# A change to a kernel

A Trainium2 kernel in raw Bass. Each change is traced through the code before it is run; then its result is given, and at the end why.

## The inputs

From the reference program:

~~~python
kernel_name = 'mk_gnn_ffn_d1_gnn_r8_d37eb0'
~~~

The reference program's inputs, by name, type and shape:

~~~text
x: float32 [6250, 256]
src: int32 [100000]
dst: int32 [100000]
L0_gnn_W1: float32 [512, 256]
L0_gnn_g1: float32 [512]
L0_gnn_b1: float32 [512]
L0_gnn_W2: float32 [256, 512]
L0_gnn_g2: float32 [256]
L0_gnn_b2: float32 [256]
L0_ffn_W1: float32 [256, 1024]
L0_ffn_b1: float32 [1024]
L0_ffn_Wg: float32 [1024, 8]
L0_ffn_bg: float32 [8]
L0_ffn_Wd: float32 [8, 1024, 256]
L0_ffn_bd: float32 [8, 256]
~~~

## The kernel

This version passes the check below. Parts that the changes do not touch are left out, as marked.

~~~python
from contextlib import ExitStack
import concourse.bass as bass
from concourse import mybir
F32, F16, I32, F32R = mybir.dt.float32, mybir.dt.float16, mybir.dt.int32, mybir.dt.float32r
I16, U8 = mybir.dt.int16, mybir.dt.uint8
ACT = mybir.ActivationFunctionType
ALU = mybir.AluOpType
AX = mybir.AxisListType
P = 128
N, C, IC, HID, NEXP, NE = 6250, 256, 512, 1024, 8, 100000
EPS = 1e-5
NT = -(-N // P)
NP_ = NT * P
LAST = N - (NT - 1) * P
KC, KI, KH = C // P, IC // P, HID // P
WIN = 5
NW = N // WIN
SB = 250
NSB = N // SB
KEYS = WIN * NT
DENSE = (28, 30)
LAG = (3, 1)
NADJ = max(DENSE)
NG = NT - DENSE[0]
NBUILT = NT - NADJ
HALF = 64
WJ = -(-HALF // WIN)
WP = NADJ * P // HALF
WB = P // HALF * WJ
GPB = WB // 2
OHR = 6
TPG = 17
SLOTS = TPG * P
PARTS = (6, 6, 5)
PT = len(PARTS)
BT = max(PARTS)
GR = 6
AHEAD = 14
GOR = 4
XT = 16
ITEMS = NT + -(-NE // (XT * P))
NTE = -(-NE // P)
ROW = 8
NROWS = 12784
EPAD = 800 * P
FAR = 8191
EW = 1024
EROWS = EPAD // EW
FULL = NE // EW // 32 * 32
assert N <= FAR and FULL + 1 == NE // EW and NE % EW
T1SCALE = 2048.0
XSCALE = 2048.0
HR = 4
XITEMS = -(-NT // 2)
W1ITEMS = KC * HID // 512
WDITEMS = NEXP * KH // 2
NABS = KH * NEXP // 2
NITEM = NABS + XITEMS + W1ITEMS + WDITEMS
RAWR, PARTR = 4, 3
def gnn_ffn_kernel(nc, x, src, dst, w1t, g1, b1, w2t, g2, b2, fw1, fb1, fwg, fbg, fwd, fbd, out, upto=99):
    with ExitStack() as ctx:
        m = Names()
        m.sem = lambda name: ctx.enter_context(nc.semaphore(name))
        early = ctx.enter_context(ExitStack())
        m.early = []
        def short_sem(name):
            m.early.append(early.enter_context(nc.semaphore(name)))
            return m.early[-1]
        m.short_sem = short_sem
        middle = ctx.enter_context(ExitStack())
        m.middle = []
        def middle_sem(name):
            m.middle.append(middle.enter_context(nc.semaphore(name)))
            return m.middle[-1]
        m.middle_sem = middle_sem
        base = 16512
        def at(name, off, shape, dt):
            return nc.alloc_sbuf_tensor_at(name, shape, dt, offset=base + off)
        R1, R2, R3, R4, R5 = 0, 52224, 102400, 152576, 177664
        END = 229368 - base
        m.at = at
        m.r1, m.r2, m.r3, m.r4, m.r5 = R1, R2, R3, R4, R5
        m.x = at("x_sb", R2, [P, NT, C], F32)
        m.table1 = at("table1", R1, [P, NT, 2 * C], F16)
        m.table2 = at("table2", R2, [P, NT, 2 * C], F16)
        m.agg1 = at("agg1", R2, [P, KC, NP_], F32)
        m.agg2 = at("agg2", R1, [P, KC, NP_], F32)
        m.adj = at("adj", R3, [P, 3, P, NT], F16)
        m.grows = at("grows", R3 + 37632, [P, GR, BT, 2 * C], F16)
        m.tmp_g = at("tmp_g", R1 + 50176, [P, 2, C], F32)
        m.xrows = at("xrows", R3 + 37632, [P, XT, 2 * C], F16)
        m.oh_x = at("oh_x", R3 + 54016, [P, XT, P], F16)
        m.wd_at, m.rows_at = R1, R1 + 4 * NEXP * KH * C
        m.ff_at = m.rows_at + 50784
        m.ring_at = m.ff_at + 36864
# ... lines 96 to 103 stand in the diff
            return take(name, [P, *shape], dt)
        m.keyrem = small("keyrem", [2, WJ, WP], F32)
        m.gsrc = small("gsrc", [NG, TPG], I32)
        m.gloc = small("gloc", [NG, TPG], F32)
        m.id32 = small("id32", [P], F32)
        m.id16 = small("id16", [P], F16)
        m.iota_r = small("iota_r", [P], F16)
        m.iota_k = small("iota_k", [KEYS + 1], F16)
        m.ones = small("ones", [P], F32)
        m.disP = small("disP", [NT], F32)
        m.disA = small("disA", [NT], F32)
        m.dis2 = small("dis2", [NT], F32)
        m.mean = small("mean", [NT], F32)
        m.rstd = small("rstd", [NT], F32)
        m.levels = small("levels", [1], I32)
        m.bstart = small("bstart", [NT + 1], F32)
        m.bn_g1 = small("bn_g1", [KI], F32)
        m.bn_b1 = small("bn_b1", [KI], F32)
        m.bn_g2 = small("bn_g2", [KC], F32)
        m.bn_b2 = small("bn_b2", [KC], F32)
        m.aff_a1 = small("aff_a1", [KI], F32)
        m.aff_b1 = small("aff_b1", [KI], F32)
        m.scale2 = small("scale2", [1], F32)
        m.sc_col = small("sc_col", [8], F32)
        m.alpha = small("alpha", [KH], F32)
        m.beta = small("beta", [KH], F32)
        m.inv_g = small("inv_g", [1], F32)
        m.w1_scale = small("w1_scale", [1], F32)
        m.unscale = small("unscale", [1], F32)
        m.b1f = small("b1f", [KH], F32)
        m.gsum, m.bsum, m.hsum = small("gsum", [KH], F32), small("bsum", [KH], F32), small("hsum", [1], F32)
        spare = Place(m, R3 + 37632 + GR * BT * 4 * C)
        m.asum, m.pw_asum, m.pw_rb = spare("asum", [P, NABS], F32), spare("pw_asum", [P, KH], F32), spare("pw_rb", [P, KH], F32)
        m.pw_prod, m.pw_inv = spare("pw_prod", [P, KH], F32), spare("pw_inv", [P, KH], F32)
        m.pw_low, m.pw_one = spare("pw_low", [P, 1], F32), spare("pw_one", [1, 2], F32)
        assert spare.next <= R5
        m.reg_base = small("reg_base", [NEXP], F32)
        m.tile_row = small("tile_row", [64], I32)
        m.tile_exp = small("tile_exp", [64], I32)
        m.stats1 = small("stats1", [KI, NSB, 6], F32)
        m.stats2 = m.at("stats2", R5 + take.next - R5 - KI * NSB * 24, [P, KC, NT, 6], F32)
        m.work = take.next
        m.ps = ctx.enter_context(nc.psum_tensor("ps", [P, 8, 512], F32))
        m.src_pad = nc.dram_tensor("src_pad", [EPAD], I32, kind="Internal").ap()
        m.dst_pad = nc.dram_tensor("dst_pad", [EPAD], I32, kind="Internal").ap()
        m.packed = nc.dram_tensor("packed", [EPAD], I32, kind="Internal").ap()
        m.edge_rows = nc.dram_tensor("edge_rows", [NROWS, P], I32, kind="Internal").ap()
        m.xn_dram = nc.dram_tensor("xn_dram", [NP_, 2 * C], F16, kind="Internal").ap()
        m.w1_dram = nc.dram_tensor("w1_dram", [W1ITEMS, P, 2 * 512], F16, kind="Internal").ap()
        m.wd_dram = nc.dram_tensor("wd_dram", [WDITEMS, P, 2 * 512], F16, kind="Internal").ap()
        m.table_dram = nc.dram_tensor("table_dram", [NP_, 2 * C], F16, kind="Internal").ap()
        m.adj_dram = nc.dram_tensor("adj_dram", [NADJ, P, P, NT], F16, kind="Internal").ap()
        m.sorted_rows = nc.dram_tensor("sorted_rows", [(NEXP + 1) * REG, RW], F32, kind="Internal").ap()
        m.prob_dram = nc.dram_tensor("prob_dram", [NP_, 1], F32, kind="Internal").ap()
        m.s_chain, m.chained = m.sem("chain"), 0
        args = Names()
        args.x, args.src, args.dst, args.out = x, src, dst, out
        args.w1t, args.g1, args.b1, args.w2t, args.g2, args.b2 = w1t, g1, b1, w2t, g2, b2
        args.fw1, args.fb1, args.fwg, args.fbg, args.fwd, args.fbd = fw1, fb1, fwg, fbg, fwd, fbd
        m.agg = aggregate_tensors(m)
        m.w1_raw, m.s_w1raw = at("w1_raw", R3, [P, KC, IC], F32), m.middle_sem("d_raw")
        lead = prepare(nc, m, args)
        if upto < 2: return m
        aggregate(nc, m, args, 0, m.table1, m.agg1, m.disA, lead)
        if upto < 3: return m
        linear(nc, m, args)
        early.close()
        middle.close()
        if upto < 4: return m
        aggregate(nc, m, args, 1, m.table2, m.agg2, m.disP)
        if upto < 5: return m
        m.gw = gate_weights(m)
        finish_gnn(nc, m, args)
        if upto < 6: return m
        ffn(nc, m, args)
        return m
class Names:
    pass
class Place:
    def __init__(self, m, start):
# ... lines 184 to 200 left out
        last = dve.scalar_tensor_tensor(y, t, 1.5, y, ALU.add, ALU.mult)
# ... lines 202 to 206 left out
def prepare(nc, m, a):
# ... lines 208 to 216 left out
    at = lambda name, off, shape, dt: m.at(name, off, shape, dt)
    dst_i, src_i = at("dst_i", m.r1, [HP, EW], I32), at("src_i", m.r1 + 4096, [HP, EW], I32)
    words, low_i = at("words", m.r1 + 8192, [HP, EW], I32), at("low_i", m.r1 + 12288, [HP, EW], I32)
    oh_l, oh_h = at("oh_l", m.r1 + 16384, [HP, NH, P], F16), at("oh_h", m.r1 + 18432, [HP, NH, NT], F16)
    below = at("below", m.r1 + 19232, [HP, NH, NT], F16)
    near = at("near", m.r3 + 12544, [P, NT, P], I32)
    take = Place(m, m.r3 + 37632)
# ... lines 224 to 227 left out
    assert take.next <= m.r3 + 37632 + GR * BT * 4 * C
# ... lines 229 to 233 left out
    step, lastrow = take("step", [P, P], F32), take("lastrow", [1, P], F32)
# ... lines 235 to 264 left out
    def sync(sp):
# ... lines 266 to 277 left out
        sp.dma_start(m.edge_rows, bass.AP(m.packed.tensor, 0, [[ROW, NROWS], [1, P]])).then_inc(s_rows, 16)
# ... lines 279 to 322 left out
    def gpsimd(pool):
# ... lines 324 to 341 left out
        def gather(q):
            for i in range(*COUNTS[q]):
                pool.indirect_dma_start(near[:, i, :], None, m.packed.rearrange("(t p) -> t p", p=P),
                                        bass.IndirectOffsetOnAxis(ap=rowi[:, i:i + 1], axis=0)).then_inc(s_near[q], 16)
        for q in range(len(EARLY) + 1):
            gather(q)
        for mat in (m.id32, m.id16, step, lastrow):
# ... lines 349 to 357 left out
        for j in range(WJ):
            pool.indirect_dma_start(edges[:, j, :], None, m.edge_rows,
                                    bass.IndirectOffsetOnAxis(ap=wi8[:, j:j + 1], axis=0)).then_inc(s_edges, 16)
        for q in range(len(EARLY) + 1, len(COUNTS)):
            gather(q)
        pool.affine_select(out=step[:, :], in_=step[:, :], compare_op=ALU.not_equal, fill=-1.0,
# ... lines 364 to 371 left out
        pool.affine_select(out=step[:, :], in_=step[:, :], compare_op=ALU.not_equal, fill=1.0,
# ... lines 373 to 376 left out
        for c in range(NR):
            pool.indirect_dma_start(lrow[:, c, :], None, m.edge_rows,
                                    bass.IndirectOffsetOnAxis(ap=lidx[:, c:c + 1], axis=0)).then_inc(s_lrow, 16)
        pool.wait_ge(s_gsrc, 1)
        pool.wait_ge(s_out, 16 * len(STORES))
    def tensor(pe):
# ... lines 383 to 412 left out
        pe.matmul(m.ps[:, 3, 0:NT], step[:, :], first[:, 0:NT], start=True, stop=False)
# ... lines 414 to 431 left out
    def vector(dve):
# ... lines 433 to 446 left out
        dve.scalar_tensor_tensor(half_words[:, :, 0], src_i[:, :], 2.0, low_i[:, :], ALU.mult, ALU.subtract).then_inc(s_words, 1)
# ... lines 448 to 501 left out
        link(dve.tensor_tensor(keyw[:, :, :], halves_of(edges[:, :, :])[:, :, :, 1], w5[:, :].unsqueeze(2).to_broadcast([WP, WJ, P]), ALU.subtract))
# ... lines 503 to 529 left out
        for i in range(NT):
            if i == LISTS:
                dve.wait_ge(s_lrow, 16 * NR)
                for c in range(NR):
                    dve.tensor_scalar(lloc[:, c, :], halves_of(lrow[:, :, :])[:, c, :, 1], gcol[:, c:c + 1], None, ALU.subtract)
# ... lines 535 to 540 left out
            dve.scalar_tensor_tensor(m.table1[:, i, C:], m.x[:, i, :], scale[:, i:i + 1], m.table1[:, i, :C],
                                     ALU.mult, ALU.subtract).then_inc(s_lo, 1)
# ... lines 543 to 568 left out
    order, at, extra = [], [], list(range(NBUILT, NG))
# ... lines 570 to 576 left out
def groups_of(step):
    if step < 0:
        return range(0)
    return range(min(GPB + AHEAD * step, GPB * NADJ), min(GPB + AHEAD * (step + 1), GPB * NADJ))
# ... lines 581 to 599 left out
    a.at, a.at_i, a.blk_i = take("x_at", [P, 1], F32), take("x_at_i", [1, 1], I32), take("x_blk_i", [1, 1], I32)
# ... lines 601 to 621 left out
def convert(m, a, args):
# ... lines 623 to 697 left out
    def low(dve, n):
# ... lines 699 to 702 left out
        if what == "x":
            k = min(2, NT - 2 * i)
            out = parts(n)[:, 0:512 * k].rearrange("p (t h c) -> p t h c", h=2, c=C)
            last = dve.tensor_tensor(out[:, :, 1, :], raw(n)[:, 0:C * k].rearrange("p (t c) -> p t c", c=C), out[:, :, 0, :], ALU.subtract)
        elif what == "w1":
            last = dve.scalar_tensor_tensor(parts(n)[:, 512:], raw(n), m.w1_scale[:, 0:1], parts(n)[:, 0:512], ALU.mult, ALU.subtract)
        else:
            k = i % (KH // 2)
            for t in range(2):
                last = dve.scalar_tensor_tensor(parts(n)[:, 512 + t * C:512 + (t + 1) * C], raw(n)[:, t * C:(t + 1) * C],
                                                m.alpha[:, 2 * k + t:2 * k + t + 1], parts(n)[:, t * C:(t + 1) * C], ALU.mult, ALU.subtract)
# ... lines 714 to 734 left out
        last = dve.tensor_scalar(a.oh_k[:, n % OHR, i, :], m.iota_k[:, :], m.keyrem[:, 0, j, w:w + 1], None, ALU.is_equal)
# ... lines 736 to 741 left out
    at = 0
    for i in range(2):
        keys = window(2 * g + i)[2] * NT
        last = pe.matmul(m.ps[:, n % 3, at:at + keys], a.oh_r[:, n % OHR, i, :], a.oh_k[:, n % OHR, i, 0:keys],
                         start=True, stop=True)
# ... lines 747 to 763 left out
def aggregate(nc, m, args, second, table, agg, dis, lead=None):
# ... lines 765 to 783 left out
    def again(eng, before, each, after=None):
# ... lines 785 to 851 left out
    def v_again(dve):
        def before():
# ... lines 854 to 865 left out
            link(dve.tensor_tensor(a.cnt[:, :], m.bstart[:, 1:NT + 1], m.bstart[:, 0:NT], ALU.subtract))
# ... lines 867 to 876 left out
            link(dve.tensor_tensor(a.first[:, :], a.end[:, 0, :], a.cnt[:, :], ALU.subtract))
            link(dve.scalar_tensor_tensor(a.first[:, :], a.first[:, :], -float(XT * P), m.bstart[:, 0:NT], ALU.mult, ALU.add))
            link(dve.tensor_copy(a.sel[:, :], a.first[:, :]))
        def each(it):
# ... lines 881 to 902 left out
            link(dve.tensor_scalar(a.loc[:, :], a.dst[:, :], a.base[:, 0:1], None, ALU.subtract), 17)
# ... lines 904 to 911 left out
            for h in range(KC):
                cols = bass.ds(b * P, P)
                link(dve.tensor_tensor(agg[:, h, cols], agg[:, h, cols], m.ps[:, 7, h * P:(h + 1) * P], ALU.add), 20 + h)
# ... lines 915 to 979 left out
    def t_again(pe):
        def each(it):
# ... lines 982 to 986 left out
            pe.matmul(m.ps[:, 3, :], a.idl[:, :], table[:, bass.ds(b, 1), :].rearrange("p a c -> p (a c)"), start=True, stop=False)
# ... lines 988 to 1026 left out
    def p_main(pool):
# ... lines 1028 to 1030 left out
        for n in range(nbat):
# ... lines 1032 to 1034 left out
            for j in range(PARTS[part]):
                pool.indirect_dma_start(m.grows[:, n % GR, j, :], None, m.table_dram,
                                        bass.IndirectOffsetOnAxis(ap=m.gsrc[:, g, part * BT + j:part * BT + j + 1], axis=0)
                                        ).then_inc(a.s_gat[n % GR], 16)
    def p_again(pool):
        def each(it):
            pool.wait_ge(a.x_idx, it * 32 + 32)
            pool.sem_inc(a.x_seen, 1)
            for j in range(XT):
                pool.indirect_dma_start(m.xrows[:, j, :], None, m.table_dram,
                                        bass.IndirectOffsetOnAxis(ap=a.src[:, j:j + 1], axis=0)).then_inc(a.x_gat, 16)
# ... lines 1046 to 1054 left out
                    for n in range(RAWR):
                        cv_load(sp, n)
                for n in items(k - 1):
                    cv_store(sp, n)
                    if n + RAWR < NITEM:
                        cv_load(sp, n + RAWR)
            for q in range(PARTR):
                sp.wait_ge(a.s_put[q], 16 * len(range(q, NITEM - NABS, PARTR)))
        else:
            for q in range(NADJ):
                sp.wait_ge(a.s_loop, q + 1)
                sp.dma_start(m.adj_dram[ORDER[q] - NBUILT, :, :, :], m.adj[:, q % 3, :, :]).then_inc(a.s_kept[q % 3], 16)
            for q in range(3):
                sp.wait_ge(a.s_kept[q], 16 * len(range(q, NADJ, 3)))
                if q == 0:
                    sp.wait_ge(a.s_dense, 1 + max(i for i in range(nd) if PLACE[i] % 3 == 0))
                    sp.dma_start(m.w1_raw[:, :, :], args.w1t.rearrange("(k p) f -> p k f", p=P)).then_inc(m.s_w1raw, 16)
    def s_again(sp):
        def each(it):
            sp.wait_ge(a.x_at, it + 1)
            sp.sem_inc(a.x_seen, 1)
            at = sp.value_load(a.at_i[0:1, 0:1], min_val=0, max_val=NE)
            for to, pad in ((a.src, m.src_pad), (a.dst, m.dst_pad)):
                sp.dma_start(to[:, :], pad[bass.ds(at, XT * P)].rearrange("(p j) -> p j", j=XT)).then_inc(a.x_idx, 16)
        again(sp, lambda: None, each)
    with nc.Block() as block:
        @block.vector
        def _(dve):
            if lead:
                lead.vector(dve)
            v_main(dve)
            v_again(dve)
        @block.tensor
        def _(pe):
            if lead:
                lead.tensor(pe)
            t_main(pe)
            t_again(pe)
        @block.scalar
        def _(act):
            if lead:
                lead.scalar(act)
            a_main(act)
        @block.gpsimd
        def _(pool):
            if lead:
                lead.gpsimd(pool)
            p_main(pool)
            p_again(pool)
        @block.sync
        def _(sp):
            if lead:
                lead.sync(sp)
            s_main(sp)
            s_again(sp)
def chain_on(m, dve):
    def link(ins):
        m.chained += 1
        ins.then_inc(m.s_chain, 1)
        dve.wait_ge(m.s_chain, m.chained)
    return link
def linear(nc, m, a):
    take = Place(m, m.work)
    w_hi, w_lo = take("w1_hi", [P, KC, IC], F32R), take("w1_lo", [P, KC, IC], F32R)
    u_hi, u_lo = take("u_hi", [P, 2, KC, SB], F32R), take("u_lo", [P, 2, KC, SB], F32R)
    mv, ve, mh = take("n1_mv", [P, KI, 2], F32), take("n1_ve", [P, KI], F32), take("n1_mh", [P, KI], F32)
    rs, tmp = take("n1_rs", [P, KI], F32), take("n1_tmp", [P, KI], F32)
    bnd, babs = take("n1_bnd", [P, KI], F32), take("n1_babs", [P, KI], F32)
    one = take("n1_one", [1, 4], F32)
    raw, raw2 = m.w1_raw, m.at("w2_raw", m.r5, [P, KI, C], F32)
    take = Place(m, m.r4)
    w2_hi, w2_lo = take("w2_hi", [P, KI, C], F32R), take("w2_lo", [P, KI, C], F32R)
    h_hi, h_lo = take("h_hi", [P, HR, KI, P], F32R), take("h_lo", [P, HR, KI, P], F32R)
    assert take.next <= m.r5
    wabs = m.at("w2_abs", m.r4 + 8192, [P, KI, C], F32)
    S = m.middle_sem
    s_raw, s_whi, s_wlo = m.s_w1raw, S("d_whi"), S("d_wlo")
    s_uhi, s_ulo, s_mm, s_h = S("d_uhi"), S("d_ulo"), S("d_mm"), S("d_h")
    s_raw2, s_w2hi, s_w2lo, s_wabs, s_bnd = S("e_raw"), S("e_whi"), S("e_wlo"), S("e_wabs"), S("e_bnd")
    s_ve, s_mh, s_rs, s_aff = S("e_ve"), S("e_mh"), S("e_rs"), S("e_aff")
# ... lines 1135 to 1141 stand in the diff
    def walk1(eng, step):
        for n in range(3):
            step(n, n % 2, n)
        with eng.Fori(1, (NSB - 3) // 2) as k:
            step(2 * k + 1, 1, None)
            step(2 * k + 2, 0, None)
        for n in range(NSB - 2, NSB):
# ... lines 1149 to 1160 stand in the diff
            sp.dma_start(raw2[:, :, :], a.w2t.rearrange("(k p) c -> p k c", p=P)).then_inc(s_raw2, 16)
            for t0, t1 in STORES:
                sp.wait_ge(s_tlo, t1 + 4)
                store_table(sp, m, m.table2, t0, t1, s_out)
                if t1 * P >= NP_ // 2 > t0 * P:
                    for k in range(2):
                        sp.dma_start(m.adj[:, back_slot(k), :, :], m.adj_dram[k, :, :, :]).then_inc(m.agg.s_back[back_slot(k)], 16)
            sp.wait_ge(s_out, 16 * len(STORES))
        @block.gpsimd
        def _(pool):
            pool.memset(mh[:, :], -0.5).then_inc(s_mh, 1)
            pool.wait_ge(s_raw2, 16)
            pool.tensor_copy(w2_hi[:, :, :], raw2[:, :, :]).then_inc(s_w2hi, 1)
            pool.wait_ge(s_w2hi, 1)
            pool.tensor_tensor(w2_lo[:, :, :], raw2[:, :, :], w2_hi[:, :, :].bitcast(F32), ALU.subtract).then_inc(s_w2lo, 1)
            for sem in m.early:
                pool.sem_clear(sem)
# ... lines 1178 to 1191 stand in the diff
            link = chain_on(m, dve)
            for h in h_of:
                dve.memset(h[:, :, N:NP_], 0.0)
            def w_low(q):
                f0, f1 = HALVES[q]
                dve.wait_ge(s_whi, q + 1)
                dve.tensor_tensor(w_lo[:, :, f0:f1], raw[:, :, f0:f1], w_hi[:, :, f0:f1].bitcast(F32), ALU.subtract).then_inc(s_wlo, 1)
            def low(s, par):
                dve.wait_ge(s_uhi, s + 1)
                dve.tensor_tensor(u_lo[:, par, :, :], m.agg1[:, :, cols1(s)], u_hi[:, par, :, :].bitcast(F32),
                                  ALU.subtract).then_inc(s_ulo, 1)
            def stats(s):
                dve.wait_ge(s_h, 2 * s + (2 + 4))
                for f in range(KI):
                    last = dve.bn_stats(m.stats1[:, f, bass.ds(s, 1), :].rearrange("p a b -> p (a b)"), h_of[f // 2][:, f % 2, cols1(s)])
                return last
            def step1(s, par, n):
                if n is None or n + 1 < NSB:
                    low(s + 1, 1 - par)
                if n is None or n >= 1:
                    stats(s - 1)
            w_low(0)
            low(0, 0)
            w_low(1)
            link(dve.scalar_tensor_tensor(babs[:, :], m.bn_b1[:, :], -1.0, m.bn_b1[:, :], ALU.mult, ALU.max))
            link(dve.scalar_tensor_tensor(bnd[:, :], m.bn_g1[:, :], -1.0, m.bn_g1[:, :], ALU.mult, ALU.max))
            dve.scalar_tensor_tensor(bnd[:, :], bnd[:, :], float(N) ** 0.5 + 1.0, babs[:, :], ALU.mult, ALU.add).then_inc(s_bnd, 1)
            walk1(dve, step1)
            link(stats(NSB - 1))
            for f in range(KI):
                last = dve.bn_aggr(mv[:, f, :], m.stats1[:, f, :, :].rearrange("p a b -> p (a b)"))
            link(last)
            dve.tensor_scalar(ve[:, :], mv[:, :, 1], EPS, None, ALU.add).then_inc(s_ve, 1)
            dve.wait_ge(s_bp, 1)
            link(dve.tensor_reduce(one[:, 0:1], m.ps[:1, 4, 0:C], AX.X, ALU.max))
            dve.wait_ge(s_rs, 1)
            link(dve.tensor_tensor(m.aff_a1[:, :], m.bn_g1[:, :], rs[:, :], ALU.mult))
            link(dve.tensor_tensor(tmp[:, :], mv[:, :, 0], m.aff_a1[:, :], ALU.mult))
            dve.tensor_tensor(m.aff_b1[:, :], m.bn_b1[:, :], tmp[:, :], ALU.subtract).then_inc(s_aff, 1)
            link(dve.tensor_scalar(one[:, 1:2], one[:, 0:1], 1e-6, 1.0 / 32768.0, ALU.max, ALU.mult))
            link(dve.reciprocal(one[:, 2:3], one[:, 1:2]))
            dve.tensor_scalar(one[:, 3:4].bitcast(I32), one[:, 2:3].bitcast(I32), 0x7F800000, None, ALU.bitwise_and).then_inc(s_sc, 1)
            dve.wait_ge(s_scB, 1)
# ... lines 1235 to 1260 stand in the diff
        def _(act):
            act.sem_inc(s_h, 4)
            act.wait_ge(s_raw, 16)
            def w_high(q):
                f0, f1 = HALVES[q]
                act.activation(w_hi[:, :, f0:f1], raw[:, :, f0:f1], ACT.Copy).then_inc(s_whi, 1)
            def high(s, par):
                act.wait_ge(s_mm, 2 * s + 2)
                act.activation(u_hi[:, par, :, :], m.agg1[:, :, cols1(s)], ACT.Copy).then_inc(s_uhi, 1)
            def evacuate(s, par):
                for q in range(2):
                    act.wait_ge(s_mm, 2 * s + (q + 1 + 4))
                    act.activation(h_of[q][:, :, cols1(s)], m.ps[:, 4 * par + 2 * q:4 * par + 2 * q + 2, 0:SB], ACT.Copy).then_inc(s_h, 1)
            def step1(s, par, n):
                if n is None or n + 1 < NSB:
                    high(s + 1, 1 - par)
                if n == 2:
                    act.wait_ge(s_raw2, 16)
                    act.activation(wabs[:, :, :], raw2[:, :, :], ACT.Abs).then_inc(s_wabs, 1)
                if n is None or n >= 1:
                    evacuate(s - 1, 1 - par)
            w_high(0)
            high(0, 0)
# ... lines 1284 to 1305 stand in the diff
        def _(pe):
            pe.sem_inc(s_mm, 4)
            pe.wait_ge(s_wlo, 1)
            def step1(s, par, n):
                pe.wait_ge(s_ulo, s + 1)
                for q in range(2):
                    if q == 1 and n == 0:
                        pe.wait_ge(s_wlo, 2)
                    pe.wait_ge(s_h, 2 * s + (q + 1))
                    for f in (2 * q, 2 * q + 1):
                        for t, (w, u) in enumerate(((w_hi, u_hi), (w_lo, u_hi), (w_hi, u_lo))):
                            for k in range(KC):
                                last = pe.matmul(m.ps[:, 4 * par + f, 0:SB], w[:, k, f * P:(f + 1) * P], u[:, par, k, :],
                                                 start=t == 0 and k == 0, stop=t == 2 and k == KC - 1)
                    last.then_inc(s_mm, 1)
            walk1(pe, step1)
            pe.wait_ge(s_h, 2 * (NSB - 1) + 4)
            pe.wait_ge(s_bnd, 1)
            pe.wait_ge(s_wabs, 1)
            for k in range(KI):
                last = pe.matmul(m.ps[:1, 4, 0:C], bnd[:, k:k + 1], wabs[:, k, :], start=k == 0, stop=k == KI - 1)
            last.then_inc(s_bp, 1)
            pe.wait_ge(s_sc, 1)
# ... lines 1329 to 1335 stand in the diff
                    for f in range(KI):
                        last = pe.matmul(m.ps[:, q, 0:C], h[:, q, f, :], w[:, f, :],
                                         start=k == 0 and f == 0, stop=k == 2 and f == KI - 1)
                last.then_inc(s_mm2, 1)
            walk2(pe, step2)
def finish_gnn(nc, m, a):
    RT, GT = 12, 4
    RG = RT // GT
    xr = m.at("x_ring", m.ring_at, [P, RT, C], F32)
    xnr = m.at("xn_ring", m.ring_at + RT * C * 4, [P, RT, 2 * C], F16)
    take = Place(m, m.work)
    mv2 = take("mv2", [P, KC, 2], F32)
    e2, ve2, mh, rs2 = take("e2", [P, 1], F32), take("ve2", [P, KC], F32), take("mh2", [P, NT], F32), take("rs2", [P, KC], F32)
    a2, b2, tmp = take("a2", [P, KC], F32), take("b2c", [P, KC], F32), take("tmp2", [P, KC], F32)
    st3, mv3 = take("st3", [P, NT, 6], F32), take("mv3", [P, NT, 2], F32)
    ve3, rs3, shift3 = take("ve3", [P, NT], F32), take("rs3", [P, NT], F32), take("shift3", [P, NT], F32)
    S = m.sem
    s_ve, s_mh, s_rs, s_aff, s_v, s_sum = (S("g_" + n) for n in ("ve", "mh", "rs", "aff", "v", "sum"))
    s_h, s_x1, s_ve3, s_rs3, s_shift3, s_wg = (S("g_" + n) for n in ("h", "x1", "ve3", "rs3", "shift3", "wg"))
    s_in = [S(f"g_in{q}") for q in range(RG)]
    pairs = [(2 * g, min(2, NT - 2 * g)) for g in range(-(-NT // 2))]
    groups = [(GT * q, min(GT, NT - GT * q)) for q in range(-(-NT // GT))]
    done = [-(-(t0 + k) // 2) for t0, k in groups]
    gw = m.gw
    with nc.Block() as block:
        @block.sync
        def _(sp):
            def load(q):
                t0, k = groups[q]
                at = t0 % RT
                if t0 + k < NT:
                    sp.dma_start(xr[:, at:at + k, :], a.x[t0 * P:(t0 + k) * P, :].rearrange("(t p) c -> p t c", p=P)).then_inc(s_in[q % RG], 16)
                else:
                    sp.dma_start(xr[:LAST, at, :], a.x[t0 * P:N, :]).then_inc(s_in[q % RG], 16)
                sp.dma_start(xnr[:, at:at + k, :], m.xn_dram[t0 * P:(t0 + k) * P, :].rearrange("(t p) c -> p t c", p=P)).then_inc(s_in[q % RG], 16)
            for q in range(RG):
                load(q)
            for q in range(len(groups) - RG):
                sp.wait_ge(s_x1, done[q])
                load(q + RG)
                if q == 3:
                    sp.dma_start(gw.wg_raw[:, :, :], a.fwg.rearrange("(k p) e -> p k e", p=P)).then_inc(gw.s_par, 16)
                    sp.dma_start(gw.bg[:, :], bass.AP(a.fbg.tensor, 0, [[0, P], [1, NEXP]])).then_inc(gw.s_par, 16)
            sp.dma_start(m.w1[:, :, :, :].rearrange("p n h c -> p n (h c)"), m.w1_dram.rearrange("n p f -> p n f")).then_inc(gw.s_w1, 16)
            sp.wait_ge(gw.s_w1, 16)
        @block.gpsimd
        def _(pool):
            pool.memset(mh[:, :], -0.5).then_inc(s_mh, 1)
            pool.wait_ge(s_mh, 1)
            pool.wait_ge(s_ve, 1)
            pool.tensor_tensor(rs2[:, :], ve2[:, :], mh[:, :KC], ALU.pow).then_inc(s_rs, 1)
            for q, (t0, k) in enumerate(groups):
                t = slice(t0, t0 + k)
                pool.wait_ge(s_ve3, q + 1)
                pool.tensor_tensor(rs3[:, t], ve3[:, t], mh[:, t], ALU.pow).then_inc(s_rs3, 1)
        @block.vector
        def _(dve):
            link = chain_on(m, dve)
            link(dve.tensor_tensor(e2[:, :], m.scale2[:, :], m.scale2[:, :], ALU.mult))
            for h in range(KC):
                last = dve.bn_aggr(mv2[:, h, :], m.stats2[:, h, :, :].rearrange("p a b -> p (a b)"))
            link(last)
            dve.scalar_tensor_tensor(ve2[:, :], e2[:, 0:1].to_broadcast([P, KC]), EPS, mv2[:, :, 1], ALU.mult, ALU.add).then_inc(s_ve, 1)
            dve.wait_ge(s_rs, 1)
            link(dve.tensor_tensor(a2[:, :], m.bn_g2[:, :], rs2[:, :], ALU.mult))
            link(dve.tensor_tensor(tmp[:, :], mv2[:, :, 0], a2[:, :], ALU.mult))
            dve.tensor_tensor(b2[:, :], m.bn_b2[:, :], tmp[:, :], ALU.subtract).then_inc(s_aff, 1)
            def residual(g):
                t0, k = pairs[g]
                q = t0 // GT
                at = t0 % RT
                dve.wait_ge(s_in[q % RG], 32 * (q // RG + 1))
                dve.wait_ge(s_h, g + 1)
                dve.scalar_tensor_tensor(m.rows[:, t0:t0 + k, 0:C], m.ps[:, g % 4, 0:k * C].rearrange("p (t c) -> p t c", c=C), 0.0,
                                         xr[:, at:at + k, :], ALU.max, ALU.add).then_inc(s_x1, 1)
            def stats(g):
                t0, k = pairs[g]
                q = t0 // GT
                dve.wait_ge(s_x1, g + 1)
                for i in range(t0, t0 + k):
# ... lines 1416 to 1443 left out
            dve.tensor_tensor(gw.wg[:, :, NEXP:], gw.wg_raw[:, :, :], gw.wg[:, :, 0:NEXP], ALU.subtract).then_inc(s_wg, 1)
# ... lines 1445 to 1483 left out
def ffn_bounds(m, a):
    raw = m.at("w1f_abs", m.r1 + 20480, [P, KC, HID], F32)
    take = Place(m, m.r1 + 28672)
# ... lines 1487 to 1555 left out
def ffn(nc, m, a):
# ... lines 1557 to 1560 left out
    m.h_hi, m.h_lo = take("h16_hi", [P, 2, KH, 2 * P], F16), take("h16_lo", [P, 2, KH, 2 * P], F16)
# ... lines 1562 to 1568 left out
def hidden_semaphores(m, tag):
# ... lines 1570 to 1578 left out
    u.split = m.sem(f"{tag}_split")
# ... lines 1580 to 1584 left out
def dve_ahead(dve, u):
    dve.sem_inc(u.xt, 1)
    dve.sem_inc(u.split, KH)
# ... lines 1588 to 1599 left out
        half, at = divmod(h * P, 512)
# ... lines 1601 to 1613 left out
def act_hidden(act, m, u, i, par, ntile, nxt):
    n = ntile * P
    i = i + u.first
    def high(h):
# ... lines 1618 to 1620 left out
        act.activation(m.h_hi[:, par, h, 0:n], m.hf[:, h, 0:n], ACT.Copy, scale=m.beta[:, h:h + 1]).then_inc(u.hi, 1)
    for h in range(KH):
        act.wait_ge(u.up, i * KH + (h + 1 + 2 * KH))
        act.wait_ge(u.split, i * KH + (h + 1))
# ... lines 1625 to 1633 left out
def dve_xt(dve, m, u, i, par, ntile):
    i = i + u.first
    dve.wait_ge(u.xthi, i + 1)
    dve.tensor_tensor(m.xt_lo[:, par, :, 0:ntile * P],
                      m.ps[:, TBANK, :].rearrange("p (k n) -> p k n", k=KC)[:, :, 0:ntile * P],
                      m.xt_hi[:, par, :, 0:ntile * P], ALU.subtract).then_inc(u.xt, 1)
def dve_hidden(dve, m, u, i, par, ntile, nxt, between={}):
# ... lines 1641 to 1643 left out
    for h in range(KH):
        if h in DVE_HIGH:
            dve.wait_ge(u.gelu, i * KH + (h + 1 + UB))
            dve.tensor_scalar(m.h_hi[:, par, h, 0:n], m.hf[:, h, 0:n], m.beta[:, h:h + 1], None, ALU.mult).then_inc(u.own, 1)
# ... lines 1648 to 1651 left out
        dve.scalar_tensor_tensor(m.h_lo[:, par, h, 0:n], m.hf[:, h, 0:n], m.beta[:, h:h + 1], m.h_hi[:, par, h, 0:n],
                                 ALU.mult, ALU.subtract).then_inc(u.split, 1)
# ... lines 1654 to 1659 left out
assert MAXT * P >= N + NEXP * (P - 1) - P + 1 and REG >= NP_ + P
# ... lines 1661 to 1669 left out
def gate(nc, m, a):
# ... lines 1671 to 1702 left out
    def steps(eng, step):
        for i in range(4):
            step(eng, i, i % 2, i)
        with eng.Fori(2, NPAIR // 2 - 1) as k:
            step(eng, 2 * k, 0, None)
            step(eng, 2 * k + 1, 1, None)
        for i in range(NPAIR - 2, NPAIR + 1):
            step(eng, i, i % 2, i)
    with nc.Block() as block:
        @block.sync
        def _(sp):
# ... lines 1714 to 1717 left out
            sp.dma_start(m.bd[:, :, :].rearrange("p e c -> p (e c)"), bass.AP(a.fbd.tensor, 0, [[0, P], [1, NEXP * C]])).then_inc(m.s_bd, 16)
# ... lines 1719 to 1721 left out
            for e in range(NEXP):
                at = sp.value_load(padi[0:1, e:e + 1], min_val=e * REG, max_val=e * REG + NP_)
                sp.dma_start(m.sorted_rows[bass.ds(at, P), :], prow[:, :]).then_inc(s_padded, 16)
# ... lines 1725 to 1728 left out
        def _(pool):
# ... lines 1730 to 1745 left out
            for i in range(NPAIR + 1 + LATE):
# ... lines 1747 to 1751 left out
                if i >= LATE:
                    pool.wait_ge(s_slot, i - LATE + 1)
                    for t in range(2 * (i - LATE), 2 * (i - LATE) + tiles(i - LATE)):
                        n = P if t < NT - 1 else LAST
                        pool.indirect_dma_start(m.sorted_rows, bass.IndirectOffsetOnAxis(ap=slot[:n, t:t + 1], axis=0),
# ... lines 1757 to 1759 left out
        def _(pe):
            pe_ahead(pe, u)
            pe.wait_ge(s_const, 8)
            def logits(pe, i, par, ntile):
                pe.wait_ge(u.split, i * KH + 2 * KH)
                pe.wait_ge(s_lgfree, i + 1)
                for j in range(ntile):
                    for n, h in enumerate((m.h_hi, m.h_lo)):
# ... lines 1768 to 1771 left out
            def ranks(pe, i, par, ntile, n):
                pe.wait_ge(s_oh, i + 1)
                if n is None or n > 3:
# ... lines 1775 to 1785 left out
            def step(pe, i, par, n):
                nxt = 0 if n == NPAIR else 1 if n == NPAIR - 1 else 2
                between = {}
                if nxt:
                    between[1] = lambda: transpose(i + 1, 1 - par, nxt)
                if n is None or n >= 3:
                    between[4] = lambda: ranks(pe, i - 3, 1 - par, 2, n)
                pe_hidden(pe, m, u, i, par, 1 if n == NPAIR else 2, between)
                if n is None or n >= 1:
                    logits(pe, i - 1, 1 - par, 2)
            transpose(0, 0, 2)
            steps(pe, step)
# ... lines 1798 to 1803 left out
        def _(act):
            act.sem_inc(u.gelu, UB)
            act_xt(act, m, u, 0, 0, 2)
            def step(act, i, par, n):
                nxt = 0 if n == NPAIR else 1 if n == NPAIR - 1 else 2
                act_hidden(act, m, u, i, par, 1 if n == NPAIR else 2, nxt)
            steps(act, step)
# ... lines 1811 to 1813 left out
        def _(dve):
# ... lines 1815 to 1819 left out
            def choose(dve, i, par, ntile):
# ... lines 1821 to 1830 left out
                lk(dve.tensor_tensor(l, l, mx[:, t].unsqueeze(2).to_broadcast([P, ntile, NEXP]), ALU.subtract), 4)
                dve.sem_inc(s_lgfree, 1)
                dve.tensor_copy(lg[:, bass.ds(2 * i, ntile), :], l)
# ... lines 1834 to 1839 left out
            def place(dve, i, par, ntile):
# ... lines 1841 to 1850 left out
                dve.tensor_copy(slot[:, bass.ds(2 * i, ntile)], slotf[:, t]).then_inc(s_slot, 1)
            def step(dve, i, par, n):
                nxt = 0 if n == NPAIR else 1 if n == NPAIR - 1 else 2
                between = {}
                if n is None or n >= 4:
                    between[0] = lambda: place(dve, i - 4, par, 2)
                if n is None or n >= 2:
                    between[3] = lambda: choose(dve, i - 2, par, 2)
                dve_hidden(dve, m, u, i, par, 1 if n == NPAIR else 2, nxt, between)
            dve_xt(dve, m, u, 0, 0, 2)
            steps(dve, step)
# ... lines 1862 to 1866 left out
            link(dve.tensor_tensor(nt[:, :], run[0:1, :], m.reg_base[0:1, :], ALU.subtract))
# ... lines 1868 to 1881 left out
            link(dve.tensor_tensor(tr_[:, :], tv[:, :], tr_[:, :], ALU.subtract))
# ... lines 1883 to 1893 left out
def experts(nc, m, a):
# ... lines 1895 to 1912 left out
    with nc.Block() as block:
        @block.sync
        def _(sp):
            def load(i, q):
                for j in range(2):
                    at = sp.value_load(m.tile_row[0:1, bass.ds(2 * i + j, 1)], min_val=0, max_val=NEXP * REG)
                    sp.dma_start(r[:, q, j, :], m.sorted_rows[bass.ds(at, P), :]).then_inc(s_row[q], 16)
# ... lines 1920 to 1926 left out
        def _(pool):
            pool.wait_ge(m.s_prob, 16)
            for i in range(NPAIR + 1):
# ... lines 1930 to 1933 left out
                if i < NPAIR:
                    pool.wait_ge(s_row[q], 32 * (i // RB4 + 1))
                    for j in range(2):
                        token = bass.IndirectOffsetOnAxis(ap=r[:, q, j, C:C + 1].bitcast(I32), axis=0)
                        pool.indirect_dma_start(pr[:, par, j, :], None, m.prob_dram, token).then_inc(s_gx[par], 16)
                if i >= 1:
                    pool.wait_ge(s_out, i + 2)
                    for j in range(2):
                        pool.indirect_dma_start(a.out, bass.IndirectOffsetOnAxis(ap=r[:, (i - 1) % RB4, j, C:C + 1].bitcast(I32), axis=0),
# ... lines 1943 to 1946 left out
        def _(pe):
# ... lines 1948 to 1950 left out
            def down(pe, i, par):
                for j in range(2):
                    e = pe.value_load(m.tile_exp[0:1, bass.ds(2 * i + j, 1)], min_val=0, max_val=NEXP - 1)
                    if j == 0:
                        pe.wait_ge(u.split, KH * i + KH * (u.first + 2))
                    pe.wait_ge(s_y, 2 * i + (j + 1))
                    for k in range(KH):
                        w_hi = m.wd[:, bass.ds(e, 1), k // 2, 0, k % 2, :].rearrange("p a c -> p (a c)")
                        w_lo = m.wd[:, bass.ds(e, 1), k // 2, 1, k % 2, :].rearrange("p a c -> p (a c)")
                        for q, (h, w) in enumerate(((m.h_hi, w_hi), (m.h_hi, w_lo), (m.h_lo, w_hi))):
# ... lines 1961 to 1963 left out
            def step(i, q, k):
                par = q % 2
                pe_hidden(pe, m, u, i, par, 2, {1: lambda: transpose(i + 1, 1 - par, (q + 1) % RB4, k * 32 + 32 * (1 + (q + 1) // RB4))})
                down(pe, i - 1, 1 - par)
# ... lines 1968 to 1970 left out
            with pe.Fori(0, (NPAIR - 2) // RB4) as k:
                for q in range(1, RB4 + 1):
                    step(k * RB4 + q, q, k)
            last = (NPAIR - 2) // RB4
            for q in range(1, NPAIR - 1 - last * RB4):
                step(last * RB4 + q, q, last)
# ... lines 1977 to 1999 left out
        def _(dve):
# ... lines 2001 to 2003 left out
            def results(i, par, k):
                e = [dve.value_load(m.tile_exp[0:1, bass.ds(2 * i + j, 1)], min_val=0, max_val=NEXP - 1) for j in range(2)]
# ... lines 2006 to 2008 left out
                for j in range(2):
                    dve.scalar_tensor_tensor(y[:, par, j, :], m.ps[:, DB + j, 0:C], m.inv_g[:, 0:1],
                                             bd[:, bass.ds(e[j], 1), :].rearrange("p a c -> p (a c)"), ALU.mult, ALU.add).then_inc(s_y, 1)
# ... lines 2012 to 2046 left out
~~~

## The check

Each version is built for the chip and then run in the instruction-level simulator with its race detector on. The run must end, and the outputs must be finite and agree with the reference within bounds. A version can fail by a data race, a semaphore race, a deadlock, NaN or inf, wrong values, a read of memory that it has not written, or a refusal by the build. The simulator fills memory that was never written with NaN and refuses most reads of bytes that still belong to an earlier tile.

## Change 1, to the kernel above

~~~diff
--- before.py
+++ after.py
@@ -96,8 +96,6 @@
         assert m.ring_at + 24576 <= R5 + 2 * WJ * WP * 4
         m.rows = at("rows", m.rows_at, [P, NT, RW], F32)
         m.w1 = at("fw1_parts", m.ff_at, [P, W1ITEMS, 2, 512], F16)
-        m.h01 = at("h01", R1, [P, 2, NP_], F32)
-        m.h23 = at("h23", R3, [P, 2, NP_], F32)
         m.end = END
         take = Place(m, R5)
         def small(name, shape, dt):
@@ -1135,7 +1133,9 @@
     s_bp, s_sc, s_scB = S("e_bp"), S("e_sc"), S("e_scB")
     s_r, s_hhi, s_split, s_mm2 = S("f_r"), S("f_hhi"), S("f_split"), S("f_mm")
     s_thi, s_tlo, s_out = S("f_thi"), S("f_tlo"), S("f_out")
-    h_of = (m.h01, m.h23)
+    h_all = m.at("h_all", m.r1, [P, 2, (m.r3 - m.r1) // 4], F32)[:, :, 0:2 * NP_].rearrange("p a (b n) -> p a b n", b=2)
+    h_of = (h_all[:, 0, :, :], h_all[:, 1, :, :])
+    four = lambda h, q: h[:, q, :, :].rearrange("p (a b) n -> p a b n", b=2)
     HALVES = [(q * IC // 2, (q + 1) * IC // 2) for q in range(2)]
     STORES = [(t, t + 7) for t in range(0, NT - 7, 7)] + [(NT - 7, NT - 3), (NT - 3, NT)]
     cols1 = lambda s: bass.ds(s * SB, SB)
@@ -1149,12 +1149,12 @@
             step(n, n % 2, n)
     def walk2(eng, step):
         for n in range(HR):
-            step(n, n, n // 2, n)
+            step(n, n, 0, n)
         with eng.Fori(1, NT // HR - 1) as k:
             for q in range(HR):
-                step(HR * k + q, q, 2 * k + q // 2, None)
+                step(HR * k + q, q, k, None)
         for n in range(NT // HR * HR - HR, NT):
-            step(n, n % HR, n // 2, n)
+            step(n, n % HR, n // HR, n)
     with nc.Block() as block:
         @block.sync
         def _(sp):
@@ -1178,14 +1178,13 @@
             pool.wait_ge(s_mh, 1)
             pool.wait_ge(s_ve, 1)
             pool.tensor_tensor(rs[:, :], ve[:, :], mh[:, :], ALU.pow).then_inc(s_rs, 1)
-            def step(i, q, pair, n):
-                cols = bass.ds(i * P, P)
-                pool.wait_ge(s_r, pair + 1)
+            def step(i, q, k, n):
                 if n is None or n >= HR:
+                    pool.wait_ge(s_r, k + 2)
                     pool.wait_ge(s_mm2, i + (1 + 2 - HR))
-                for f in range(2):
-                    last = pool.tensor_copy(h_hi[:, q, 2 * f:2 * f + 2, :], h_of[f][:, :, cols])
-                last.then_inc(s_hhi, 1)
+                else:
+                    pool.wait_ge(s_r, n // 2 + 1)
+                pool.tensor_copy(four(h_hi, q), h_all[:, :, :, bass.ds(i * P, P)]).then_inc(s_hhi, 1)
             walk2(pool, step)
         @block.vector
         def _(dve):
@@ -1235,26 +1234,22 @@
             link(dve.tensor_copy(m.scale2[:, :], m.ps[:, 5, 0:1]))
             link(dve.tensor_scalar(m.dis2[:, :], m.disP[:, :], m.scale2[:, 0:1], None, ALU.mult))
             dve.sem_inc(s_tlo, 4)
-            def split(i, q, pair, n):
-                cols = bass.ds(i * P, P)
+            def split(i, q, n):
                 if n is None or n >= HR:
                     dve.wait_ge(s_mm2, i + (1 + 2 - HR))
                 dve.wait_ge(s_hhi, i + 1)
-                for f in range(2):
-                    last = dve.tensor_tensor(h_lo[:, q, 2 * f:2 * f + 2, :], h_of[f][:, :, cols],
-                                             h_hi[:, q, 2 * f:2 * f + 2, :].bitcast(F32), ALU.subtract)
-                last.then_inc(s_split, 1)
+                dve.tensor_tensor(four(h_lo, q), h_all[:, :, :, bass.ds(i * P, P)], four(h_hi, q).bitcast(F32), ALU.subtract).then_inc(s_split, 1)
             def table_low(i, bank):
                 dve.wait_ge(s_thi, i + 1)
                 dve.scalar_tensor_tensor(m.table2[:, bass.ds(i, 1), C:].rearrange("p a c -> p (a c)"), m.ps[:, bank, 0:C],
                                          m.dis2[:, bass.ds(i, 1)], m.table2[:, bass.ds(i, 1), :C].rearrange("p a c -> p (a c)"),
                                          ALU.mult, ALU.subtract).then_inc(s_tlo, 1)
-            def step2(i, q, pair, n):
+            def step2(i, q, k, n):
                 if n is None or n + 1 < NT:
-                    split(i + 1, (q + 1) % HR, pair, None if n is None else n + 1)
+                    split(i + 1, (q + 1) % HR, None if n is None else n + 1)
                 if n is None or n >= 1:
                     table_low(i - 1, (q - 1) % HR)
-            split(0, 0, 0, 0)
+            split(0, 0, 0)
             walk2(dve, step2)
             table_low(NT - 1, (NT - 1) % HR)
         @block.scalar
@@ -1284,22 +1279,25 @@
             w_high(1)
             walk1(act, step1)
             evacuate(NSB - 1, 0)
-            def relu(pair, width):
-                for f in range(KI):
-                    h = h_of[f // 2][:, f % 2, bass.ds(pair * 2 * P, width)]
+            def relu(t, width, fs):
+                for f in fs:
+                    h = h_of[f // 2][:, f % 2, bass.ds(t * P, width)]
                     last = act.activation(h, h, ACT.Relu, bias=m.aff_b1[:, f:f + 1], scale=m.aff_a1[:, f:f + 1])
-                last.then_inc(s_r, 1)
+                return last
             def table_high(i, bank):
                 act.wait_ge(s_mm2, i + (1 + 2))
                 act.activation(m.table2[:, bass.ds(i, 1), :C].rearrange("p a c -> p (a c)"), m.ps[:, bank, 0:C], ACT.Copy,
                                scale=m.dis2[:, bass.ds(i, 1)]).then_inc(s_thi, 1)
-            def step2(i, q, pair, n):
-                if q % 2 == 0 and (n is None or n + 2 < NT):
-                    relu(pair + 1, 2 * P if n is None or n + 3 < NT else P)
+            def step2(i, q, k, n):
+                if q < 2 and (n is None or n - q + HR < NT):
+                    last = relu(i + (HR - q), P * (HR if n is None else min(HR, NT - (n - q + HR))), (2 * q, 2 * q + 1))
+                    if q == 1:
+                        last.then_inc(s_r, 1)
                 if n is None or n >= 1:
                     table_high(i - 1, (q - 1) % HR)
             act.wait_ge(s_aff, 1)
-            relu(0, 2 * P)
+            for t in (0, 2):
+                relu(t, 2 * P, range(KI)).then_inc(s_r, 1)
             walk2(act, step2)
             table_high(NT - 1, (NT - 1) % HR)
         @block.tensor
@@ -1329,7 +1327,7 @@
             pe.matmul(m.ps[:, 5, 0:1], m.ones[0:1, :], one[0:1, 3:4], start=True, stop=True).then_inc(s_scB, 1)
             pe.sem_inc(s_mm2, 2)
             pe.wait_ge(s_w2lo, 1)
-            def step2(i, q, pair, n):
+            def step2(i, q, k, n):
                 pe.wait_ge(s_split, i + 1)
                 pe.wait_ge(s_tlo, i + 1)
                 for k, (h, w) in enumerate(((h_hi, w2_hi), (h_hi, w2_lo), (h_lo, w2_hi))):
~~~

### Trace

1. Hunks in order.
 - The allocations `m.h01` (R1) and `m.h23` (R3) go.
 - `linear` gains `h_all` at `m.r1`, `h_of` as two views of it, and the `four` view of a ring slot.
 - `walk2` passes a group number `k` in place of `pair`.
 - Pool: the `s_r` waits change, and two copies into `h_hi` become one.
 - DVE: two subtractions into `h_lo` become one; `step2` loses `pair`.
 - ACT: `relu` works on groups of up to four tiles, split over two steps; `s_r` is raised per group after two initial pairs.
 - PE: `step2` renames its argument.

2. Addresses of `h_all`. The shape is [P, 2, (102400-0)//4] = [P, 2, 25600] F32, or 204800 bytes per partition. END is 229368-16512 = 212856, so it fits. NT = 49 and NP_ = 6272, so `0:2 * NP_` keeps 12544 columns per half. Half 0 covers bytes 0 to 50176, the old `h01`. Half 1 starts at 25600*4 = 102400 = R3 and ends at 152576, the old `h23`. `(b n)` with b=2 gives strides 25600, 6272, 1. Every `h_of[f // 2][:, f % 2, ...]` therefore names the old bytes.

3. Does the full allocation clobber anything? The gap 50176 to 102400 contains `agg1` and `table2` (R2 = 52224, 50176 bytes). The slice removes it from every access. Half 1 ends exactly at R4, where `w2_hi` starts. The passing code already lays named tensors over one another at fixed offsets, and the bytes accessed here have the same writers under the same views: `evacuate` writes columns 0 to 6249 and `dve.memset(h[:, :, N:NP_], 0.0)` writes the rest before any `relu`.

4. Are the new operands legal? The pool source has free dims [2, 2, 128] with steps 25600, 6272, 1. The Trainium skill's SBUF page puts the partition in dim 0 alone and says a step of 32768 elements does not fit the 16-bit field; 25600 is below that. Neither later step is used to reach another partition. The DVE `tensor_tensor` has three free dims per operand. The skill's page on DVE scalar operands names a layout of three 3-D patterns, and the partition count is carried separately according to the SBUF page, so three free dims fit. `four(h_hi, q)` splits four contiguous rows of 128 into 2 by 2, matching (a,b) = (f // 2, f % 2), so element order is f = 0, 1, 2, 3 on both sides. All starts are partition 0, so the two DVE inputs share a quadrant. Pool touches SBUF only.

5. `walk2` trips. The prologue is n = 0..3 with k = 0. `Fori(1, 49 // 4 - 1)` is k = 1..10, giving i = 4..43. The tail is n = 44..48, with q = 0, 1, 2, 3, 0 and k = 11, 11, 11, 11, 12. All tiles 0..48 occur once.

6. `relu` coverage. Before the walk, t=0 and t=2 with width 256 cover tiles 0-3 for all four f, and `s_r` = 2. At n=0, q=0: `relu(4, 512, (0, 1))`. At n=1, q=1: `relu(1 + 3 = 4, 512, (2, 3))`, then `s_r` = 3. In loop trip k=5: i=20 and 21 both give t=24, and `s_r` becomes 8. At k=10: t=44, columns 5632 to 6143, `s_r` = 13. At n=44: 48 < 49, width P*min(4, 1) = 128, t=48. At n=45: t = 45+3 = 48, f (2, 3), `s_r` = 14. At n=48: 52 is not below 49, so nothing. Each tile receives the affine and ReLU exactly once for every f; the in-place form is not applied twice.

7. Pool waits. For n=0, 1 the wait is 1 (tiles 0, 1); for n=2, 3 it is 2. For k=1 the wait is 3, raised after tiles 4-7. For k=10 it is 12, raised in ACT trip 9 after t=40. For n=44 it is 13, after tiles 44-47. For n=48, k=12 gives 14, after tile 48. The q=0 half (f 0, 1) carries no increment of its own: is it finished by the q=1 increment? The skill's PSUM page states ScalarE's queue is strict FIFO, and a `table_high` wait on PE plus further activations lie between the halves. The increment rides on the last activation, not on a trailing sequencer instruction, so it covers what was issued before.

8. DVE's `split` reads `h_all` after `s_hhi` only. Pool reaches `s_hhi` for tile i only after its `s_r` wait, and the increment sits on the single copy that writes all four rows. ACT does not return to a tile after its group, so its next in-place writes are on other columns. `table2` writes fall in the excluded gap.

9. Ring reuse. Pool for tile i waits `s_mm2` at i-1; with the base of 2 that means i-3 completed PE steps, so step i-4 is done with slot q. That step had itself waited on `s_split`, so the DVE read of `h_hi` is done too. DVE `split(4, 0, 4)` waits 3, meaning PE step 0 is done. In-loop and tail calls pass None or n+1, both taking the wait. These values are unchanged.

10. Can the coarser groups close a cycle? Tile 4k needs ACT step 4k-3, whose `relu` stands before `table_high(4k-4)`; ACT gets there after `table_high(4k-5)`. PE step 4k-5 needs `s_tlo` at 4k-4, which with the base of 4 is 4k-8 real increments, up to `table_low(4k-9)`. DVE blocks on tile 4k in step 4k-1, after `table_low(4k-3)`. For k=1: tile 4 needs `s_r` 3 from ACT step 1, after only `table_high` of nothing in step 0. For tile 48: ACT step 45 needs PE step 43, which does not need tile 48. No cycle; there is slack at both ends.

11. Remaining hazard: does a `relu` up to seven tiles ahead overwrite raw values still wanted? `stats` is finished before `s_aff`, which ACT waits for first, and `bn_stats` is the only raw reader. The padding columns of tile 48 are memset before that same chain. The PE hunk only renames an argument that the inner `for k` already shadows, and its body does not use it as a group number. Uses of `m.h01` in lines left out cannot be seen.

12. Weighing: the riskiest new access is pool's single copy across both halves for tiles 4k..4k+3. `pool.wait_ge(s_r, k + 2)` matches the group counts at k=1, 10, 11 and 12, and the 25600-element step fits its field. No fault was found; the forecast is a pass.

Verdict before the run: it passes the check (chance of passing: 91 in 100).

### Result

The version passed the check. It also gave the right result on a Trainium2 chip.

## Why change 1 passed

A near version read memory that it had not written, or went out of bounds:

~~~text
RuntimeError: Attempt to read data for sbuf tensor h_all_10011 (id: 164) accessed memory that's potentially conflicting with
  - h01_61 (line 78, 
~~~

From that version to this one:

~~~diff
--- before.py
+++ after.py
@@ -97,6 +97,4 @@
         m.rows = at("rows", m.rows_at, [P, NT, RW], F32)
         m.w1 = at("fw1_parts", m.ff_at, [P, W1ITEMS, 2, 512], F16)
-        m.h01 = at("h01", R1, [P, 2, NP_], F32)
-        m.h23 = at("h23", R3, [P, 2, NP_], F32)
         m.end = END
         take = Place(m, R5)
@@ -1136,6 +1134,6 @@
     s_r, s_hhi, s_split, s_mm2 = S("f_r"), S("f_hhi"), S("f_split"), S("f_mm")
     s_thi, s_tlo, s_out = S("f_thi"), S("f_tlo"), S("f_out")
-    h_of = (m.h01, m.h23)
     h_all = m.at("h_all", m.r1, [P, 2, (m.r3 - m.r1) // 4], F32)[:, :, 0:2 * NP_].rearrange("p a (b n) -> p a b n", b=2)
+    h_of = (h_all[:, 0, :, :], h_all[:, 1, :, :])
     four = lambda h, q: h[:, q, :, :].rearrange("p (a b) n -> p a b n", b=2)
     HALVES = [(q * IC // 2, (q + 1) * IC // 2) for q in range(2)]
~~~

The easiest place to break is the name under which the activations are written and read. Pool and DVE now read `h_all[:, :, :, bass.ds(i * P, P)]` at R1 and R3. The writers go through `h_of`: the DVE memset of the padding, `evacuate`, and the in-place `relu`. The line that keeps it right is `h_of = (h_all[:, 0, :, :], h_all[:, 1, :, :])`, which makes every writer and reader use one tensor.

The near version kept `m.h01`, `m.h23` and `h_of = (m.h01, m.h23)` while Pool read through `h_all`. Its message says a read of `h_all` met memory potentially conflicting with `h01`. The bytes were the intended ones, but they belonged to another tensor. That ownership rule comes from the check's statement and the message. The two views cover identical addresses, so likely only the checker objects; the near version on a chip is not run.

The wider copy also needs all four rows of a tile. Two initial increments cover tiles 0 to 3. Each later group raises `s_r` on its last activation, and `pool.wait_ge(s_r, k + 2)` asks 3 for tiles 4 to 7, 12 for 40 to 43 and 14 for tile 48. ScalarE's strict FIFO queue, stated by the Trainium skill's PSUM page, puts the half with f 0 and 1 first.

The trace in hindsight. The forecast was right. Step 3 decided it: the memset and `evacuate` write through `h_of`, now views of `h_all`. It gave ownership little weight, though, and never said that a second name over the same bytes would be refused. Steps 5 to 7 carry the other real risk, and their group counts recount correctly (`s_r` 8 after trip 5, 13 after trip 10, 14 after n=45). Step 7 has one false clause: "a `table_high` wait on PE plus further activations lie between the halves". For tiles 4 to 7 nothing lies between, since `table_high` needs n >= 1; the queue order alone carries that group. The pass and the chip result settle step 4's doubt about the three free dims and the 25600-element step, and step 11's about left-out uses of `m.h01`.

To carry over. When separate tensors are replaced by one tensor over the same addresses to allow a wider access, check that every read of those bytes goes through the tensor that last wrote them. Equal addresses do not satisfy this checker.
